# A change to a kernel

A Trainium2 kernel in raw Bass. Each change is traced through the code before it is run; then its result is given, and at the end why.

## The inputs

From the reference program:

~~~python
kernel_name = 'mk_conv_seq_d2_conv_nchw256_95fe4f'
~~~

The reference program's inputs, by name, type and shape:

~~~text
x: float32 [4, 256, 64, 64]
L0_conv_Wq: float32 [32, 256]
L0_conv_bq: float32 [32]
L0_conv_Wk: float32 [32, 256]
L0_conv_bk: float32 [32]
L0_conv_Wv: float32 [256, 256]
L0_conv_bv: float32 [256]
L0_conv_gamma: float32 [1]
L1_conv_theta_w: float32 [32, 256]
L1_conv_theta_b: float32 [32]
L1_conv_phi_w: float32 [32, 256]
L1_conv_phi_b: float32 [32]
L1_conv_g_w: float32 [128, 256]
L1_conv_g_b: float32 [128]
L1_conv_out_w: float32 [256, 128]
L1_conv_out_b: float32 [256]
L1_conv_gamma: float32 [1]
~~~

## The kernel

This version passes the check below. Parts that the changes do not touch are left out, as marked.

~~~python
from collections import namedtuple
from contextlib import ExitStack
import concourse.bass as bass
from concourse import mybir
B, C, N = 4, 256, 4096
P = 128
DK = C // 8
DV = C // 2
CT = C // P
R3 = 3 * DK
CH = 512
NCH = N // CH
SUBS = CH // P
IMG_W = 64
PW = IMG_W // 2
KT = (N // P, N // 4 // P)
KC = (N // CH, N // 4 // CH)
VT = (CT, 1)
WCOLS = 2 * R3 + C + DV
W_KQ, W_V, W_G = (0, R3), 2 * R3, 2 * R3 + C
COL_KQ, COL_BV, COL_BG, COL_BO, COL_G0, COL_G1 = (0, 1), 2, 4, 5, 7, 8
NCOLS = 9
PHASE = NCH * KT[0], NCH * KT[1]
IMAGE = sum(PHASE)
TILES = B * IMAGE
RING = 4
SRING = 3
AHEAD, SPLIT_AHEAD, SUM_AHEAD = 3, 2, 2
QSLOTS = 12
ASLOTS, PSLOTS = 4, 2
X0, X1, Y, S0, S1, S2, O0, A = range(8)
Job = namedtuple("Job", "name l b c k")
Entry = namedtuple("Entry", "place job")
def tile_no(l, b, n, t=0):
    return b * IMAGE + l * PHASE[0] + n * KT[l] + t
def tile_at(g):
    b, r = divmod(g, IMAGE)
    l = int(r >= PHASE[0])
    n, t = divmod(r - l * PHASE[0], KT[l])
    return l, b, n, t
def chunk_no(l, b, n):
    return (2 * b + l) * NCH + n
def chunk_before(l, b, n):
    k = chunk_no(l, b, n) - 1
    return (k // NCH % 2, k // (2 * NCH), k % NCH) if k >= 0 else None
def gated(l, b):
    return l == 1 or b == 0
def begin_step(h, ahead):
    l, b, _, _ = tile_at(h)
    return max(h - ahead, tile_no(l, b, 0) if gated(l, b) else 0)
def begun_at(g, ahead):
    return [h for h in range(g, min(g + ahead + 1, TILES)) if begin_step(h, ahead) == g]
def make_plan():
    before, during, bank = {}, {}, {}
    def on(job, at):
        bank[job] = at
        return job
    def maxima(l, b, n, kc, sub, at):
        return on(Job("ST", l, b, n, kc * SUBS + sub), at)
    def project0(b, c, banks):
        k, v0, v1 = banks
        return (on(Job("K0", 0, b, c, 0), k), Job("K0L", 0, b, c, 0),
                on(Job("V0", 0, b, c, 0), v0), Job("V0L", 0, b, c, 0),
                on(Job("V0", 0, b, c, 1), v1), Job("V0L", 0, b, c, 1))
    def rounding(l, b, c):
        return [Job("X", l, b, c, 0)] + [Job("XL", l, b, c, k) for k in range(CT)]
    def put(g, place, *jobs):
        for job in jobs:
            during.setdefault(g, []).append(Entry(place, job))
# ... lines 70 to 78 left out
    begin += [maxima(0, 0, 0, NCH - 1, s, (X0, O0, A, X1)[s]) for s in range(SUBS)]
    begin.append(on(Job("M", 0, 0, 0, 0), X0))
    before[0] = begin
    for b in range(B):
        more = b + 1 < B
        for n in range(NCH):
            g = tile_no(0, b, n)
            prev = chunk_before(0, b, n)
            if prev is not None:
                put(g, 1, on(Job("D2", *prev, 0), X1))
                if prev[0] == 0:
                    c, h = prev[2], g
                    put(h + 1, 1, Job("N", *prev, 0))
                    put(h + 3, 1, Job("N", *prev, 1))
                    put(h + 5, 1, Job("X", 1, b, c, 0))
                    put(h + 6, 1, Job("XL", 1, b, c, 0))
                    put(h + 8, 1, Job("XL", 1, b, c, 1))
                    put(h + 10, 1, on(Job("K1", 1, b, c, 0), X1))
                    put(h + 11, 1, Job("K1K", 1, b, c, 0), Job("K1Q", 1, b, c, 0))
                    put(h + 12, 1, Job("K1M", 1, b, c, 0), Job("K1L", 1, b, c, 0))
                    put(h + 13, 3, on(Job("G1", 1, b, c, 0), X1))
                    put(h + 15, 1, on(Job("T1", 1, b, c, 0), X1))
                    put(h + 16, 1, Job("T1L", 1, b, c, 0))
                else:
                    for k in range(CT):
                        put(g + 3 + 2 * k, 1, on(Job("Z", *prev, k), X1))
                        put(g + 3 + 1 + 2 * k, 1, Job("ZA", *prev, k))
            put(g + 22, 1, Job("XB", 0, b, n, 0))
            if n + 1 < NCH:
                steps = sorted(([(t, 3, X0) for t in range(25)]
                         + [(t, 1, X1) for t in (19, 20, 21, 22, 23, 24, 25)]), key=lambda e: e[:2])
                for i, (t, place, at) in enumerate(steps):
                    put(g + t, place, maxima(0, b, n + 1, i // SUBS, i % SUBS, at))
                put(g + 27, 1, Job("M", 0, b, n + 1, 0))
            else:
                for i, (t, place, at) in enumerate([(t, 3, X0) for t in range(28)]):
                    put(g + t, place, maxima(1, b, i // SUBS, 0, i % SUBS, at))
                if more:
                    for c in range(2):
                        put(g + 20 + 5 * c, 1, Job("X", 0, b + 1, c, 0))
                        put(g + 21 + 5 * c, 1, Job("XL", 0, b + 1, c, 0))
                        put(g + 23 + 5 * c, 1, Job("XL", 0, b + 1, c, 1))
            put(g + KT[0] - 1, 2, on(Job("D1", 0, b, n, 0), X1))
        last, c = (0, b, NCH - 1), NCH - 1
        d2 = on(Job("D2", *last, 0), X0)
        k1, g1 = on(Job("K1", 1, b, c, 0), X0), on(Job("G1", 1, b, c, 0), S0)
        t1 = on(Job("T1", 1, b, c, 0), S0)
        st = [maxima(1, b, 0, 1, s, (X1, Y, S1, S2)[s]) for s in range(SUBS)]
        m0 = on(Job("M", 1, b, 0, 0), X1)
        add = [Job("N", *last, k) for k in range(CT)]
        rnd = rounding(1, b, c)
        k1k, k1q, k1m, k1l = (Job(name, 1, b, c, 0) for name in ("K1K", "K1Q", "K1M", "K1L"))
# ... lines 131 to 194 left out
        entries.sort(key=lambda e: e.place)
    return before, during, end, bank
BEFORE, DURING, END, BANK = make_plan()
def job_order():
    for g in range(TILES):
        for job in BEFORE.get(g, ()):
            yield job
        for entry in DURING.get(g, ()):
            yield entry.job
    for job in END:
        yield job
USE, USES = {}, [0] * 8
ROUND, HIGH = {}, {}
LAST_READ = []
ROW_OF = {}
for _job in job_order():
    if _job in BANK:
        USE[_job] = USES[BANK[_job]]
        USES[BANK[_job]] += 1
    if _job.name == "X":
        ROUND[_job] = len(ROUND)
        LAST_READ.append(Job("G1", 1, _job.b, _job.c, 0) if _job.l else Job("V0", 0, _job.b, _job.c, 1))
    if _job.name in ("M", "D2") and _job not in BANK:
        ROW_OF[_job] = sum(j.name == _job.name for j in ROW_OF)
    if _job.name in ("K0", "V0", "K1Q", "K1K", "T1"):
        HIGH[_job] = len(HIGH)
LAST_MAX, LAST_ON_Y, LAST_ON = {}, {}, {}
for _job in job_order():
    if _job.name == "ST":
        LAST_MAX[_job[1:4]] = _job
    if BANK.get(_job) == Y:
        LAST_ON_Y[_job.b + 1 if _job.l else _job.b] = _job
for _g, _jobs in BEFORE.items():
    for _job in _jobs:
        if _job in BANK and BANK[_job] >= S0:
            LAST_ON[_g, BANK[_job]] = _job
def build(nc, x_d, w_d, wo_d, cols_d, y_d):
    f32, f32r = mybir.dt.float32, mybir.dt.float32r
    ALU, ACT, AX = mybir.AluOpType, mybir.ActivationFunctionType, mybir.AxisListType
    x_v = x_d.rearrange("b (t p) n -> p (b t) n", p=P)
    y_v = y_d.rearrange("b (t p) n -> p (b t) n", p=P)
    w_v = w_d.rearrange("(t p) m -> p t m", p=P)
    spill_v = nc.dram_tensor("spill", [B, C, N], f32, kind="Internal").ap().rearrange("b (t p) n -> p (b t) n", p=P)
    r_rows = nc.dram_tensor("r_rows", [2 * B * NCH, CH], f32, kind="Internal").ap()
    ctx = ExitStack()
    with ctx:
        def sb(name, shape, dt=f32):
            return ctx.enter_context(nc.sbuf_tensor(name, shape, dt))
        def pb(name):
            return ctx.enter_context(nc.psum_tensor(name, [P, CH], f32))
        def sem(name):
            return ctx.enter_context(nc.semaphore(name))
        xa = [sb(f"xa{i}", [P, CT, CH]) for i in range(ASLOTS)]
# ... lines 248 to 262 left out
        gbv = sb("gbv", [P, CT])
        cb = sb("cb", [P, CT])
        ident = sb("ident", [P, P])
        ident_r = sb("ident_r", [P, P], f32r)
        ones = sb("ones", [P, 1])
        mx0 = sb("mx0", [P, SUBS, KC[0]])
        mx1 = sb("mx1", [P, NCH, SUBS, KC[1]])
        nm_wide = sb("nm_wide", [P, SUBS, R3 + 2], f32r)
        nm_cols, nm_turned = sb("nm_cols", [P, DK], f32r), sb("nm_turned", [P, DK])
        r_cols, r_turned = sb("r_cols", [P, DK]), sb("r_turned", [P, DK])
        psums = sb("psums", [P, CH])
        rsum = sb("rsum", [P, SUBS])
        osb = sb("osb", [P, CT, CH])
        zc = sb("zc", [P, CT, CH])
        gpool = sb("gpool", [P, P])
        ppool = sb("ppool", [2 * DK, P])
        s_ps = [pb(f"s_ps{i}") for i in range(SRING)]
        o_ps = [pb(f"o_ps{i}") for i in range(2)]
        acc = pb("acc")
        aux = (pb("aux0"), pb("aux1"), o_ps[1], *s_ps, o_ps[0], acc)
# ... lines 283 to 287 left out
            sem("pool_setup"), sem("dve_setup"), sem("act_setup"), sem("pe_setup"))
        s_full, p_ready, ph_ready, pl_ready = sem("s_full"), sem("p_ready"), sem("ph_ready"), sem("pl_ready")
        av_done, acc_done = sem("av_done"), sem("acc_done")
        full = [sem(f"full{i}") for i in range(len(aux))]
        free = [sem(f"free{i}") for i in range(len(aux))]
        xh_ready, xl_ready, high_ready = sem("xh_ready"), sem("xl_ready"), sem("high_ready")
        xb_ready, x1_ready, y_ready = sem("xb_ready"), sem("x1_ready"), sem("y_ready")
        ppool_ready, key1_ready = sem("ppool_ready"), sem("key1_ready")
        mx_chain, rsum_ready, normed = sem("mx_chain"), sem("rsum_ready"), sem("normed")
        nm_turn, nm_in, r_out, r_in, scaled = (
            sem("nm_turn"), sem("nm_in"), sem("r_out"), sem("r_in"), sem("scaled"))
        r_turn = sem("r_turn")
        psums_ready, o_act, o_dve = sem("psums_ready"), sem("o_act"), sem("o_dve")
        def chunk(n):
            return slice(n * CH, (n + 1) * CH)
        def q_slot(l, b, n):
            return chunk_no(l, b, n) % QSLOTS
        def image0(b, n):
            return b * NCH + n
        def a_slot(l, b, n):
            k = chunk_no(l, b, n)
            return k % ASLOTS, k // ASLOTS
        def x_of(b, c):
            p = image0(b, c)
            if p < ASLOTS:
                return xa[p], xa_in[p], 16
            p -= ASLOTS
            return xp[p % PSLOTS], xp_in[p % PSLOTS], 16 * (p // PSLOTS + 1)
        def wait(eng, sem_, value):
            if value > 0:
                eng.wait_ge(sem_, value)
        def wait_full(eng, job):
            eng.wait_ge(full[BANK[job]], USE[job] + 1)
        def wait_free(eng, job):
            eng.wait_ge(free[BANK[job]], USE[job] + 1)
        def wait_scaled(eng, l, b, c):
            job = Job("D2", l, b, c, 0)
            if job in BANK:
                wait_free(eng, job)
            else:
                eng.wait_ge(scaled, ROW_OF[job] + 1)
        KQ_K, KQ_Q, NM = slice(0, 2 * DK), slice(2 * DK, R3), slice(R3, R3 + 2)
        K1, LK, LQ = slice(0, DK), slice(2 * DK, R3), slice(DK, 2 * DK)
        block = ctx.enter_context(nc.Block())
        @block.sync
        def _(sp):
            def load_p(p):
                b, c = divmod(p, NCH)
                dst, loaded, _ = x_of(b, c)
                sp.dma_start(dst[:, :, :], x_v[:, b * CT:(b + 1) * CT, chunk(c)]).then_inc(loaded, 16)
            def load_a(l, b, n):
                slot, _ = a_slot(l, b, n)
                source = spill_v if l else x_v
                sp.dma_start(xa[slot][:, :, :], source[:, b * CT:(b + 1) * CT, chunk(n)]).then_inc(xa_in[slot], 16)
            def store_a(l, b, n):
                slot, turn = a_slot(l, b, n)
                target = y_v if l else spill_v
                if l:
                    sp.wait_ge(y_ready, CT * image0(b, n) + CT)
                else:
                    sp.wait_ge(x1_ready, CT * image0(b, n) + CT)
                sp.dma_start(target[:, b * CT:(b + 1) * CT, chunk(n)], xa[slot][:, :, :]).then_inc(xa_out[slot], 16)
            def reload(l, b, n):
                nxt = chunk_no(l, b, n) + ASLOTS
                if nxt < B * 2 * NCH:
                    slot, turn = a_slot(l, b, n)
                    sp.wait_ge(xa_out[slot], 16 * (turn + 1))
                    if l == 0:
                        sp.wait_ge(xl_ready, CT * ROUND[Job("X", 1, b, n, 0)] + CT)
                    load_a(nxt // NCH % 2, nxt // (2 * NCH), nxt % NCH)
            def entry(job):
                name, l, b, c, k = job
                row = chunk_no(l, b, c)
                if name in ("N", "ZA") and k == CT - 1:
                    store_a(l, b, c)
                elif name == "XL" and l == 1 and k == CT - 1:
                    reload(0, b, c)
                elif name == "M" and job in ROW_OF:
                    i = ROW_OF[job]
                    sp.wait_ge(nm_turn, i + 1)
                    row = queries[NM, q_slot(l, b, c), :].bitcast(f32).rearrange("h (s i r) -> h s i r", i=SUBS, r=DK)
                    for q in range(SUBS):
                        sp.dma_start(row[:, :, q, :], nm_turned[q * DK:q * DK + 2 * SUBS, :]).then_inc(nm_in, 16)
                elif name == "D1" and Job("D2", l, b, c, 0) in ROW_OF:
                    i = ROW_OF[Job("D2", l, b, c, 0)]
                    sp.wait_ge(r_turn, i + 1)
                    out = r_rows[row].rearrange("(s i r) -> s i r", i=SUBS, r=DK)
                    for q in range(SUBS):
                        sp.dma_start(out[:, q, :], r_turned[q * DK:q * DK + SUBS, :]).then_inc(r_out, 16)
                    sp.wait_ge(r_out, 16 * SUBS * (i + 1))
                    wait(sp, scaled, i)
                    sp.dma_start(rb[:, :], r_rows[row:row + 1, :].broadcast_to([P, CH])).then_inc(r_in, 16)
            for p in range(ASLOTS + PSLOTS):
                load_p(p)
            late = {}
            with nc.allow_non_contiguous_dma(reason="rows of one value per partition"):
                for g in range(TILES):
                    for job in late.get(g, ()):
                        reload(*job[1:4])
                    for job in BEFORE.get(g, ()):
                        entry(job)
# ... lines 389 to 391 left out
                            late.setdefault(g + 2, []).append(e.job)
                for job in END:
                    entry(job)
            for slot in range(ASLOTS):
                sp.wait_ge(xa_out[slot], 16 * (B * 2 * NCH // ASLOTS))
        @block.gpsimd
        def _(pool):
            nc.gpsimd.memset(ident[:, :], 0.0).then_inc(pool_setup, 1)
            nc.gpsimd.memset(ones[:, :], 1.0)
            nc.gpsimd.memset(nm_wide[:, :, :].bitcast(f32), 0.0)
            nc.gpsimd.memset(nm_cols[:, :].bitcast(f32), 0.0)
            nc.gpsimd.memset(r_cols[:, :], 0.0)
            pool.wait_ge(pool_setup, 1)
            nc.gpsimd.affine_select(out=ident[:, :], in_=ident[:, :], compare_op=ALU.not_equal, fill=1.0,
                                    base=0, pattern=[[-1, P]], channel_multiplier=1).then_inc(pool_setup, 1)
            def split_prob(h):
                i = h % RING
                pool.wait_ge(ph_ready, h + 1)
                wait(pool, av_done, h - RING + 1)
                nc.gpsimd.tensor_tensor(out=prob_l[:, i, :], in0=prob[:, i, :], in1=prob_h[:, i, :].bitcast(f32),
                                        op=ALU.subtract).then_inc(pl_ready, 1)
            def entry(job):
                name, l, b, c, k = job
                if name == "XL":
                    r = ROUND[Job("X", l, b, c, 0)]
                    src = xa[a_slot(0, b, c)[0]] if l else x_of(b, c)[0]
                    pool.wait_ge(xh_ready, r + 1)
                    nc.gpsimd.tensor_tensor(out=xl[r % 2][:, k, :], in0=src[:, k, :],
                                            in1=xh[r % 2][:, k, :].bitcast(f32),
                                            op=ALU.subtract).then_inc(xl_ready, 1)
                elif name == "N":
                    slot, _ = a_slot(0, b, c)
                    pool.wait_ge(xb_ready, CT * image0(b, c) + CT)
                    if k == 0:
                        pool.wait_ge(normed, image0(b, c) + 1)
                    else:
                        wait_scaled(pool, 0, b, c)
                    nc.gpsimd.tensor_tensor(out=xa[slot][:, k, :], in0=osb[:, k, :], in1=xa[slot][:, k, :],
                                            op=ALU.add).then_inc(x1_ready, 1)
                elif name == "ZA":
                    slot, turn = a_slot(1, b, c)
                    pool.wait_ge(xa_in[slot], 16 * (turn + 1))
                    wait_free(pool, Job("Z", 1, b, c, k))
                    nc.gpsimd.tensor_tensor(out=xa[slot][:, k, :], in0=zc[:, k, :], in1=xa[slot][:, k, :],
                                            op=ALU.add).then_inc(y_ready, 1)
            for g in range(TILES):
                for job in BEFORE.get(g, ()):
                    entry(job)
                for h in begun_at(g, SPLIT_AHEAD):
                    split_prob(h)
                for e in DURING.get(g, ()):
                    entry(e.job)
            for job in END:
                entry(job)
        @block.scalar
        def _(act):
            act.dma_start(w_sb, w_v).then_inc(w_in, 16)
            act.dma_start(wo[:, :], wo_d).then_inc(cols_in, 16)
            act.dma_start(cols[:, :], cols_d).then_inc(cols_in, 16)
            act.wait_ge(cols_in, 32)
            for ct in range(CT):
                nc.scalar.activation(gbv[:, ct:ct + 1], cols[:, COL_BV + ct:COL_BV + ct + 1], ACT.Copy,
                                     scale=cols[:, COL_G0:COL_G0 + 1]).then_inc(act_setup, 1)
            def load_p(p):
                b, c = divmod(p, NCH)
                dst, loaded, _ = x_of(b, c)
                act.dma_start(dst[:, :, :], x_v[:, b * CT:(b + 1) * CT, chunk(c)]).then_inc(loaded, 16)
            def exps(h):
                i, s = h % RING, h % SRING
                act.wait_ge(s_full, h + 1)
                wait(act, pl_ready, h - RING + 1)
                wait(act, acc_done, h - RING + 1)
                nc.scalar.activation(prob[:, i, :], s_ps[s][:, :], ACT.Exp).then_inc(p_ready, 1)
                wait(act, av_done, h - RING + 1)
                nc.scalar.activation(prob_h[:, i, :], s_ps[s][:, :], ACT.Exp).then_inc(ph_ready, 1)
            def copy_o(l, b, n):
                act.wait_ge(av_done, tile_no(l, b, n, KT[l] - 1) + 1)
                prev = chunk_before(l, b, n)
                if prev is not None:
                    if prev[0] == 0:
                        act.wait_ge(x1_ready, CT * image0(*prev[1:]) + CT)
                    else:
                        wait_scaled(act, *prev)
                nc.scalar.activation(osb[:, 0, :], o_ps[0][:, :], ACT.Copy).then_inc(o_act, 1)
            def copy_acc(l, b, n):
                prev = chunk_before(l, b, n)
                if prev is not None:
                    wait_full(act, Job("D1", *prev, 0))
                act.wait_ge(acc_done, tile_no(l, b, n, KT[l] - 1) + 1)
                nc.scalar.activation(psums[:, :], acc[:, :], ACT.Copy).then_inc(psums_ready, 1)
            def biased(l, dst, src, rows):
                return nc.scalar.activation(dst, src, ACT.Identity, bias=cols[rows, COL_KQ[l]:COL_KQ[l] + 1])
            def entry(job):
                name, l, b, c, k = job
                bank = aux[BANK[job]] if job in BANK else None
                if name == "X":
                    r = ROUND[job]
                    if l:
                        src = xa[a_slot(0, b, c)[0]]
                        act.wait_ge(x1_ready, CT * image0(b, c) + CT)
                    else:
                        src, loaded, count = x_of(b, c)
                        act.wait_ge(loaded, count)
                    if r >= 2:
                        wait_full(act, LAST_READ[r - 2])
                    nc.scalar.activation(xh[r % 2][:, :, :], src[:, :, :], ACT.Copy).then_inc(xh_ready, 1)
                elif name == "XB":
                    slot, turn = a_slot(0, b, c)
                    act.wait_ge(xa_in[slot], 16 * (turn + 1))
                    if image0(b, c) < ASLOTS:
                        act.wait_ge(xl_ready, CT * ROUND[Job("X", 0, 0, c, 0)] + CT)
                    for ct in range(CT):
                        nc.scalar.activation(xa[slot][:, ct, :], xa[slot][:, ct, :], ACT.Identity,
                                             bias=gbv[:, ct:ct + 1]).then_inc(xb_ready, 1)
                elif name in ("K0", "K1Q"):
                    q = queries[:, q_slot(l, b, c), :]
                    if l:
                        job = Job("K1", 1, b, c, 0)
                        bank = aux[BANK[job]]
                    wait_full(act, job)
                    if l == 0:
                        biased(0, keys[0][KQ_K, chunk(c)], bank[KQ_K, :], KQ_K)
                    biased(l, q[KQ_Q, :], bank[KQ_Q, :], KQ_Q)
                    biased(l, q[0:DK, :], bank[KQ_Q, :], KQ_Q).then_inc(high_ready, 1)
                elif name == "K1K":
                    act.wait_ge(ppool_ready, image0(b, c) + 1)
                    biased(1, keys[1][KQ_K, c * P:(c + 1) * P], ppool[:, :], KQ_K).then_inc(high_ready, 1)
                elif name == "V0":
                    wait_full(act, job)
                    at = c * SUBS + 2 * k
                    nc.scalar.activation(vh[0][:, at:at + 2, :], bank[:, :].rearrange("p (t m) -> p t m", t=2),
                                         ACT.Copy).then_inc(high_ready, 1)
                    p = image0(b, c) + PSLOTS
                    if k == 1 and ASLOTS + PSLOTS <= p < B * NCH:
                        load_p(p)
                elif name == "T1":
                    wait_full(act, job)
                    nc.scalar.activation(vh[1][:, c, :], bank[:, 0:P], ACT.Copy).then_inc(high_ready, 1)
                elif name == "Z":
                    j = image0(b, c)
                    wait(act, y_ready, CT * (j - 1) + k + 1)
                    wait_full(act, job)
                    nc.scalar.activation(zc[:, k, :], bank[:, :], ACT.Identity, bias=cb[:, k:k + 1],
                                         scale=cols[:, COL_G1:COL_G1 + 1]).then_inc(free[BANK[job]], 1)
            act.wait_ge(act_setup, 2)
            act.wait_ge(dve_setup, 4)
            for g in range(TILES):
                l, b, n, t = tile_at(g)
                if t == 0 and g:
                    copy_o(*chunk_before(l, b, n))
                for job in BEFORE.get(g, ()):
# ... lines 543 to 553 left out
        def _(dve):
            nc.vector.memset(keys[0][NM, :].bitcast(f32), 1.0)
            nc.vector.memset(keys[1][NM, :].bitcast(f32), 1.0)
            dve.wait_ge(w_in, 16)
            nc.vector.tensor_copy(wh[:, :, :], w_sb).then_inc(dve_setup, 1)
            dve.wait_ge(dve_setup, 1)
            nc.vector.tensor_tensor(out=wl[:, :, :], in0=w_sb, in1=wh[:, :, :].bitcast(f32),
                                    op=ALU.subtract).then_inc(dve_setup, 1)
            dve.wait_ge(cols_in, 32)
            dve.wait_ge(pool_setup, 2)
# ... lines 564 to 567 left out
            dve.wait_ge(dve_setup, 3)
            nc.vector.tensor_scalar(cb[:, :], cb[:, :], cols[:, COL_G1:COL_G1 + 1], None,
                                    ALU.mult).then_inc(dve_setup, 1)
            def add_prob(h):
                l, b, n, t = tile_at(h)
                i = h % RING
                dve.wait_ge(p_ready, h + 1)
                if t == 0:
                    wait(dve, psums_ready, chunk_no(l, b, n))
                    if (h, A) in LAST_ON:
                        wait_free(dve, LAST_ON[h, A])
                    nc.vector.tensor_copy(acc[:, :], prob[:, i, :]).then_inc(acc_done, 1)
                else:
                    dve.wait_ge(acc_done, h)
                    nc.vector.tensor_tensor(out=acc[:, :], in0=prob[:, i, :], in1=acc[:, :],
                                            op=ALU.add).then_inc(acc_done, 1)
            def copy_o(b, n):
                dve.wait_ge(av_done, tile_no(0, b, n, KT[0] - 1) + 1)
                prev = chunk_before(0, b, n)
                if prev is not None:
                    if prev[0] == 0:
                        dve.wait_ge(x1_ready, CT * image0(*prev[1:]) + CT)
                    else:
                        wait_full(dve, Job("Z", *prev, CT - 1))
                nc.vector.tensor_copy(osb[:, 1, :], o_ps[1][:, :]).then_inc(o_dve, 1)
            def low(dst, src, scalar, hi):
                if scalar is None:
                    return nc.vector.tensor_tensor(out=dst, in0=src, in1=hi.bitcast(f32), op=ALU.subtract)
                return nc.vector.scalar_tensor_tensor(out=dst, in0=src, scalar=scalar, in1=hi.bitcast(f32),
                                                      op0=ALU.add, op1=ALU.subtract)
            def pool_max(dst, src):
                return nc.vector.tensor_reduce(
                    out=dst.rearrange("p (h w) -> p h w", w=PW),
                    in_=src.rearrange("p (h a w b) -> p h w a b", a=2, b=2, w=PW), axis=AX.XY, op=ALU.max)
            chained = [0]
            def chain(ins):
                ins.then_inc(mx_chain, 1)
                chained[0] += 1
                dve.wait_ge(mx_chain, chained[0])
            def maximum(job):
# ... lines 608 to 613 left out
                if LAST_MAX[l, b, n] != job:
                    ins.then_inc(free[BANK[job]], 1)
                    return
                chain(ins)
# ... lines 618 to 625 left out
                chain(nc.vector.tensor_copy(hi, nm))
                nc.vector.tensor_tensor(out=lo, in0=nm, in1=hi.bitcast(f32), op=ALU.subtract).then_inc(free[BANK[job]], 1)
                if rows not in BANK:
                    dve.wait_ge(free[BANK[job]], USE[job] + 1)
                    wait(dve, nm_in, 16 * SUBS * ROW_OF[rows])
                    nc.vector.transpose(out=nm_turned[:, :], in_=nm_cols[:, :].bitcast(f32)).then_inc(nm_turn, 1)
            def entry(job):
                name, l, b, c, k = job
                bank = aux[BANK[job]] if job in BANK else None
                if name == "ST":
                    maximum(job)
                elif name == "M" and job in BANK:
                    wait_full(dve, job)
                    nc.vector.tensor_copy(queries[NM, q_slot(l, b, c), :], bank[NM, :]).then_inc(
                        free[BANK[job]], 1)
                elif name == "D1":
                    wait_full(dve, job)
                    scale = Job("D2", l, b, c, 0)
                    if scale in BANK:
                        nc.vector.reciprocal(rsum[:, :], bank[:, 0:SUBS]).then_inc(free[BANK[job]], 1)
                    else:
                        nc.vector.reciprocal(r_cols[:, 0:SUBS], bank[:, 0:SUBS]).then_inc(free[BANK[job]], 1)
                        wait_free(dve, job)
                        wait(dve, r_out, 16 * SUBS * ROW_OF[scale])
                        nc.vector.transpose(out=r_turned[:, :], in_=r_cols[:, :]).then_inc(r_turn, 1)
                elif name == "D2":
                    if job in BANK:
                        wait_full(dve, job)
                        recip, done = bank, free[BANK[job]]
                    else:
                        dve.wait_ge(r_in, 16 * (ROW_OF[job] + 1))
                        recip, done = bank, scaled
                    dve.wait_ge(o_act, chunk_no(l, b, c) + 1)
                    prev = chunk_before(l, b, c)
                    if l == 0:
                        for ct in range(CT):
                            if ct == 1:
                                dve.wait_ge(o_dve, image0(b, c) + 1)
                            nc.vector.scalar_tensor_tensor(
                                out=osb[:, ct, :], in0=osb[:, ct, :], scalar=cols[:, COL_G0:COL_G0 + 1],
                                in1=recip[:, :], op0=ALU.mult, op1=ALU.mult).then_inc(
                                    normed if ct == 0 else done, 1)
                    else:
                        if prev[0] == 0:
                            dve.wait_ge(x1_ready, CT * image0(*prev[1:]) + CT)
                        else:
                            wait_full(dve, Job("Z", *prev, CT - 1))
                        nc.vector.tensor_tensor(out=osb[:, 1, :], in0=osb[:, 0, :], in1=recip[:, :],
                                                op=ALU.mult).then_inc(done, 1)
                elif name == "G1":
                    wait_full(dve, job)
                    prev = image0(b, c) - 1
                    if prev >= 0:
                        wait_full(dve, Job("T1", 1, prev // NCH, prev % NCH, 0))
                    pool_max(gpool[:, :], bank[:, :]).then_inc(free[BANK[job]], 1)
                elif name == "K1":
                    wait_full(dve, job)
                    prev = image0(b, c) - 1
                    if prev >= 0:
                        dve.wait_ge(high_ready, HIGH[Job("K1K", 1, prev // NCH, prev % NCH, 0)] + 1)
                        dve.wait_ge(key1_ready, prev + 1)
                    pool_max(ppool[:, :], bank[KQ_K, :]).then_inc(ppool_ready, 1)
                elif name == "K1M":
                    at = slice(c * P, (c + 1) * P)
                    dve.wait_ge(high_ready, HIGH[Job("K1K", 1, b, c, 0)] + 1)
                    dve.wait_ge(ppool_ready, image0(b, c) + 1)
                    low(keys[1][LK, at], ppool[K1, :], cols[K1, COL_KQ[1]:COL_KQ[1] + 1],
                        keys[1][K1, at]).then_inc(key1_ready, 1)
# ... lines 694 to 735 left out
        def _(pe):
# ... lines 737 to 756 left out
            def value(parts, l, t, ct):
                return parts[l][:, t, ct * P:(ct + 1) * P]
# ... lines 759 to 782 left out
            def conv(dst, w0, width, r):
                first = True
                pe.wait_ge(xh_ready, r + 1)
                for kt in range(CT):
                    for w in (wh, wl):
                        mm(dst, w[:, kt, w0:w0 + width], xh[r % 2][:, kt, :], start=first, stop=False)
                        first = False
                for kt in range(CT):
                    pe.wait_ge(xl_ready, CT * r + kt + 1)
                    last = mm(dst, wh[:, kt, w0:w0 + width], xl[r % 2][:, kt, :], start=False, stop=kt == CT - 1)
                return last
            def entry(job):
                if job not in BANK:
                    return
                name, l, b, c, k = job
                at, dst = BANK[job], aux[BANK[job]]
                wait(pe, free[at], USE[job])
                if at == Y and l == 1 or at == Y and b > 0:
                    pe.wait_ge(o_dve, image0(b if l else b - 1, NCH - 1) + 1)
                if at == O0 and b > 0:
                    pe.wait_ge(o_act, chunk_no(0, b - 1, NCH - 1) + 1)
                if name == "ST":
                    kc, sub = divmod(k, SUBS)
                    if l:
                        pe.wait_ge(key1_ready, image0(b, 4 * kc + 3) + 1)
                    else:
                        wait_free(pe, Job("K0", 0, b, kc, 0))
                    wait_free(pe, Job("K1" if l else "K0", l, b, c, 0))
                    last = mm(dst[:, :], queries[0:R3, q_slot(l, b, c), sub * P:(sub + 1) * P],
                              keys[l][0:R3, chunk(kc)], start=True, stop=True)
                elif name == "M":
                    wait_free(pe, LAST_MAX[l, b, c])
                    for s in range(SUBS):
                        last = mm(dst[0:R3 + 2, s * P:(s + 1) * P], nm_wide[:, s, :], ident_r[:, :], start=True, stop=True)
                elif name == "D1":
                    pe.wait_ge(psums_ready, chunk_no(l, b, c) + 1)
                    for s in range(SUBS):
                        last = mm(dst[:, s:s + 1], psums[:, s * P:(s + 1) * P], ones[:, 0:1], start=True, stop=True)
                elif name == "D2":
                    wait_free(pe, Job("D1", l, b, c, 0))
                    for s in range(SUBS):
                        last = mm(dst[:, s * P:(s + 1) * P], rsum[:, s:s + 1].broadcast_to([P, P]), ident[:, :],
                                  start=True, stop=True)
                elif name == "Z":
                    wait_scaled(pe, l, b, c)
                    last = mm(dst[:, :], wo[:, k * P:(k + 1) * P], osb[:, 1, :], start=True, stop=True)
                elif name in ("K0", "K1"):
                    last = conv(dst[0:R3, :], W_KQ[l], R3, ROUND[Job("X", l, b, c, 0)])
                elif name == "G1":
                    last = conv(dst[:, :], W_G, DV, ROUND[Job("X", 1, b, c, 0)])
                elif name == "T1":
                    wait_free(pe, Job("G1", 1, b, c, 0))
                    last = nc.tensor.transpose(dst[:, 0:P], gpool[:, :], ident[:, :])
                elif name == "V0":
                    r = ROUND[Job("X", 0, b, c, 0)]
                    pe.wait_ge(xl_ready, CT * r + CT)
                    for i in range(2):
                        pos = slice((2 * k + i) * P, (2 * k + i + 1) * P)
                        part = dst[:, i * C:(i + 1) * C]
                        first = True
                        for kt in range(CT):
                            for w in (wh, wl):
                                mm(part, xh[r % 2][:, kt, pos], w[:, kt, W_V:W_V + C], start=first, stop=False)
                                first = False
                        for kt in range(CT):
                            last = mm(part, xl[r % 2][:, kt, pos], wh[:, kt, W_V:W_V + C], start=False,
                                      stop=kt == CT - 1)
                last.then_inc(full[at], 1)
            for g in range(TILES):
                l, b, n, t = tile_at(g)
                entries = DURING.get(g, ())
                def entries_at(place):
                    for e in entries:
                        if e.place == place:
                            entry(e.job)
# ... lines 858 to 873 left out
def kernel(x, L0_conv_Wq, L0_conv_bq, L0_conv_Wk, L0_conv_bk, L0_conv_Wv, L0_conv_bv, L0_conv_gamma,
# ... lines 875 to 879 left out
    def stacked(k, q, axis):
        return np.concatenate([np.asarray(k), np.asarray(k), np.asarray(q)], axis=axis)
# ... lines 882 to 899 left out
    ins = [nc.dram_tensor(k, a.shape, f32, kind="ExternalInput").ap() for k, a in arrays.items()]
    y = nc.dram_tensor("y", (B, C, N), f32, kind="ExternalOutput").ap()
# ... lines 902 to 905 left out
~~~

## The check

Each version is built for the chip and then run in the instruction-level simulator with its race detector on. The run must end, and the outputs must be finite and agree with the reference within bounds. A version can fail by a data race, a semaphore race, a deadlock, NaN or inf, wrong values, a read of memory that it has not written, or a refusal by the build. The simulator fills memory that was never written with NaN and refuses most reads of bytes that still belong to an earlier tile.

## Change 1, to the kernel above

~~~diff
--- before.py
+++ after.py
@@ -43,6 +43,8 @@
 def chunk_before(l, b, n):
     k = chunk_no(l, b, n) - 1
     return (k // NCH % 2, k // (2 * NCH), k % NCH) if k >= 0 else None
+def wide(l, b, n):
+    return l == 0 and n < NCH - 1
 def gated(l, b):
     return l == 1 or b == 0
 def begin_step(h, ahead):
@@ -85,9 +87,14 @@
             g = tile_no(0, b, n)
             prev = chunk_before(0, b, n)
             if prev is not None:
-                put(g, 1, on(Job("D2", *prev, 0), X1))
+                if wide(*prev):
+                    for k in range(SUBS):
+                        put(g + k, 1, Job("R", *prev, k))
+                    put(g + SUBS, 1, Job("D2", *prev, 0))
+                else:
+                    put(g, 1, on(Job("D2", *prev, 0), X1))
                 if prev[0] == 0:
-                    c, h = prev[2], g
+                    c, h = prev[2], g + SUBS
                     put(h + 1, 1, Job("N", *prev, 0))
                     put(h + 3, 1, Job("N", *prev, 1))
                     put(h + 5, 1, Job("X", 1, b, c, 0))
@@ -105,8 +112,8 @@
                         put(g + 3 + 1 + 2 * k, 1, Job("ZA", *prev, k))
             put(g + 22, 1, Job("XB", 0, b, n, 0))
             if n + 1 < NCH:
-                steps = sorted(([(t, 3, X0) for t in range(25)]
-                         + [(t, 1, X1) for t in (19, 20, 21, 22, 23, 24, 25)]), key=lambda e: e[:2])
+                steps = sorted(([(t, 3 if t else 1, X0) for t in range(25)]
+                         + [(t, 1, X1) for t in (6, 8, 21, 22, 23, 24, 25)]), key=lambda e: e[:2])
                 for i, (t, place, at) in enumerate(steps):
                     put(g + t, place, maxima(0, b, n + 1, i // SUBS, i % SUBS, at))
                 put(g + 27, 1, Job("M", 0, b, n + 1, 0))
@@ -118,6 +125,8 @@
                         put(g + 20 + 5 * c, 1, Job("X", 0, b + 1, c, 0))
                         put(g + 21 + 5 * c, 1, Job("XL", 0, b + 1, c, 0))
                         put(g + 23 + 5 * c, 1, Job("XL", 0, b + 1, c, 1))
+            if wide(0, b, n):
+                put(g + KT[0] - SUM_AHEAD, 3, Job("PL", 0, b, n, 0))
             put(g + KT[0] - 1, 2, on(Job("D1", 0, b, n, 0), X1))
         last, c = (0, b, NCH - 1), NCH - 1
         d2 = on(Job("D2", *last, 0), X0)
@@ -214,7 +223,7 @@
     if _job.name == "X":
         ROUND[_job] = len(ROUND)
         LAST_READ.append(Job("G1", 1, _job.b, _job.c, 0) if _job.l else Job("V0", 0, _job.b, _job.c, 1))
-    if _job.name in ("M", "D2") and _job not in BANK:
+    if _job.name in ("M", "D2") and _job not in BANK and not (_job.name == "D2" and wide(*_job[1:4])):
         ROW_OF[_job] = sum(j.name == _job.name for j in ROW_OF)
     if _job.name in ("K0", "V0", "K1Q", "K1K", "T1"):
         HIGH[_job] = len(HIGH)
@@ -235,7 +244,6 @@
     y_v = y_d.rearrange("b (t p) n -> p (b t) n", p=P)
     w_v = w_d.rearrange("(t p) m -> p t m", p=P)
     spill_v = nc.dram_tensor("spill", [B, C, N], f32, kind="Internal").ap().rearrange("b (t p) n -> p (b t) n", p=P)
-    r_rows = nc.dram_tensor("r_rows", [2 * B * NCH, CH], f32, kind="Internal").ap()
     ctx = ExitStack()
     with ctx:
         def sb(name, shape, dt=f32):
@@ -269,8 +277,8 @@
         mx1 = sb("mx1", [P, NCH, SUBS, KC[1]])
         nm_wide = sb("nm_wide", [P, SUBS, R3 + 2], f32r)
         nm_cols, nm_turned = sb("nm_cols", [P, DK], f32r), sb("nm_turned", [P, DK])
-        r_cols, r_turned = sb("r_cols", [P, DK]), sb("r_turned", [P, DK])
-        psums = sb("psums", [P, CH])
+        psums, psums_l = sb("psums", [P, CH], f32r), sb("psums_l", [P, CH], f32r)
+        ones_r = sb("ones_r", [P, P], f32r)
         rsum = sb("rsum", [P, SUBS])
         osb = sb("osb", [P, CT, CH])
         zc = sb("zc", [P, CT, CH])
@@ -294,9 +302,8 @@
         xb_ready, x1_ready, y_ready = sem("xb_ready"), sem("x1_ready"), sem("y_ready")
         ppool_ready, key1_ready = sem("ppool_ready"), sem("key1_ready")
         mx_chain, rsum_ready, normed = sem("mx_chain"), sem("rsum_ready"), sem("normed")
-        nm_turn, nm_in, r_out, r_in, scaled = (
-            sem("nm_turn"), sem("nm_in"), sem("r_out"), sem("r_in"), sem("scaled"))
-        r_turn = sem("r_turn")
+        nm_turn, nm_in = sem("nm_turn"), sem("nm_in")
+        low_sums, inverted = sem("low_sums"), sem("inverted")
         psums_ready, o_act, o_dve = sem("psums_ready"), sem("o_act"), sem("o_dve")
         def chunk(n):
             return slice(n * CH, (n + 1) * CH)
@@ -321,11 +328,7 @@
         def wait_free(eng, job):
             eng.wait_ge(free[BANK[job]], USE[job] + 1)
         def wait_scaled(eng, l, b, c):
-            job = Job("D2", l, b, c, 0)
-            if job in BANK:
-                wait_free(eng, job)
-            else:
-                eng.wait_ge(scaled, ROW_OF[job] + 1)
+            wait_free(eng, Job("D1" if wide(l, b, c) else "D2", l, b, c, 0))
         KQ_K, KQ_Q, NM = slice(0, 2 * DK), slice(2 * DK, R3), slice(R3, R3 + 2)
         K1, LK, LQ = slice(0, DK), slice(2 * DK, R3), slice(DK, 2 * DK)
         block = ctx.enter_context(nc.Block())
@@ -368,15 +371,6 @@
                     row = queries[NM, q_slot(l, b, c), :].bitcast(f32).rearrange("h (s i r) -> h s i r", i=SUBS, r=DK)
                     for q in range(SUBS):
                         sp.dma_start(row[:, :, q, :], nm_turned[q * DK:q * DK + 2 * SUBS, :]).then_inc(nm_in, 16)
-                elif name == "D1" and Job("D2", l, b, c, 0) in ROW_OF:
-                    i = ROW_OF[Job("D2", l, b, c, 0)]
-                    sp.wait_ge(r_turn, i + 1)
-                    out = r_rows[row].rearrange("(s i r) -> s i r", i=SUBS, r=DK)
-                    for q in range(SUBS):
-                        sp.dma_start(out[:, q, :], r_turned[q * DK:q * DK + SUBS, :]).then_inc(r_out, 16)
-                    sp.wait_ge(r_out, 16 * SUBS * (i + 1))
-                    wait(sp, scaled, i)
-                    sp.dma_start(rb[:, :], r_rows[row:row + 1, :].broadcast_to([P, CH])).then_inc(r_in, 16)
             for p in range(ASLOTS + PSLOTS):
                 load_p(p)
             late = {}
@@ -398,9 +392,9 @@
         def _(pool):
             nc.gpsimd.memset(ident[:, :], 0.0).then_inc(pool_setup, 1)
             nc.gpsimd.memset(ones[:, :], 1.0)
+            nc.gpsimd.memset(ones_r[:, :].bitcast(f32), 1.0)
             nc.gpsimd.memset(nm_wide[:, :, :].bitcast(f32), 0.0)
             nc.gpsimd.memset(nm_cols[:, :].bitcast(f32), 0.0)
-            nc.gpsimd.memset(r_cols[:, :], 0.0)
             pool.wait_ge(pool_setup, 1)
             nc.gpsimd.affine_select(out=ident[:, :], in_=ident[:, :], compare_op=ALU.not_equal, fill=1.0,
                                     base=0, pattern=[[-1, P]], channel_multiplier=1).then_inc(pool_setup, 1)
@@ -478,7 +472,10 @@
                 if prev is not None:
                     wait_full(act, Job("D1", *prev, 0))
                 act.wait_ge(acc_done, tile_no(l, b, n, KT[l] - 1) + 1)
-                nc.scalar.activation(psums[:, :], acc[:, :], ACT.Copy).then_inc(psums_ready, 1)
+                if not wide(l, b, n):
+                    wait(act, y_ready, CT * (image0(b, n) - 1 if l else NCH * b) + 1 if b or n and l else 0)
+                nc.scalar.activation(psums[:, :] if wide(l, b, n) else zc[:, 0, :], acc[:, :],
+                                     ACT.Copy).then_inc(psums_ready, 1)
             def biased(l, dst, src, rows):
                 return nc.scalar.activation(dst, src, ACT.Identity, bias=cols[rows, COL_KQ[l]:COL_KQ[l] + 1])
             def entry(job):
@@ -530,6 +527,7 @@
                 elif name == "Z":
                     j = image0(b, c)
                     wait(act, y_ready, CT * (j - 1) + k + 1)
+                    wait_full(act, Job("D1", 1, b, c, 0))
                     wait_full(act, job)
                     nc.scalar.activation(zc[:, k, :], bank[:, :], ACT.Identity, bias=cb[:, k:k + 1],
                                          scale=cols[:, COL_G1:COL_G1 + 1]).then_inc(free[BANK[job]], 1)
@@ -574,6 +572,9 @@
                 dve.wait_ge(p_ready, h + 1)
                 if t == 0:
                     wait(dve, psums_ready, chunk_no(l, b, n))
+                    prev = chunk_before(l, b, n)
+                    if prev is not None and wide(*prev):
+                        dve.wait_ge(low_sums, prev[1] * (NCH - 1) + prev[2] + 1)
                     if (h, A) in LAST_ON:
                         wait_free(dve, LAST_ON[h, A])
                     nc.vector.tensor_copy(acc[:, :], prob[:, i, :]).then_inc(acc_done, 1)
@@ -638,23 +639,27 @@
                     wait_full(dve, job)
                     nc.vector.tensor_copy(queries[NM, q_slot(l, b, c), :], bank[NM, :]).then_inc(
                         free[BANK[job]], 1)
-                elif name == "D1":
+                elif name == "PL":
+                    dve.wait_ge(psums_ready, chunk_no(l, b, c) + 1)
+                    nc.vector.tensor_tensor(out=psums_l[:, :], in0=acc[:, :], in1=psums[:, :].bitcast(f32),
+                                            op=ALU.subtract).then_inc(low_sums, 1)
+                elif name == "D1" and not wide(l, b, c):
                     wait_full(dve, job)
-                    scale = Job("D2", l, b, c, 0)
-                    if scale in BANK:
-                        nc.vector.reciprocal(rsum[:, :], bank[:, 0:SUBS]).then_inc(free[BANK[job]], 1)
-                    else:
-                        nc.vector.reciprocal(r_cols[:, 0:SUBS], bank[:, 0:SUBS]).then_inc(free[BANK[job]], 1)
-                        wait_free(dve, job)
-                        wait(dve, r_out, 16 * SUBS * ROW_OF[scale])
-                        nc.vector.transpose(out=r_turned[:, :], in_=r_cols[:, :]).then_inc(r_turn, 1)
+                    nc.vector.reciprocal(rsum[:, :], bank[:, 0:SUBS]).then_inc(free[BANK[job]], 1)
+                elif name == "R":
+                    sums = Job("D1", l, b, c, 0)
+                    bank = aux[BANK[sums]]
+                    wait_full(dve, sums)
+                    at = slice(k * P, (k + 1) * P)
+                    nc.vector.reciprocal(bank[:, at], bank[:, at]).then_inc(inverted, 1)
                 elif name == "D2":
                     if job in BANK:
                         wait_full(dve, job)
                         recip, done = bank, free[BANK[job]]
                     else:
-                        dve.wait_ge(r_in, 16 * (ROW_OF[job] + 1))
-                        recip, done = bank, scaled
+                        sums = Job("D1", l, b, c, 0)
+                        dve.wait_ge(inverted, SUBS * (b * (NCH - 1) + c + 1))
+                        recip, done = aux[BANK[sums]], free[BANK[sums]]
                     dve.wait_ge(o_act, chunk_no(l, b, c) + 1)
                     prev = chunk_before(l, b, c)
                     if l == 0:
@@ -816,8 +821,12 @@
                         last = mm(dst[0:R3 + 2, s * P:(s + 1) * P], nm_wide[:, s, :], ident_r[:, :], start=True, stop=True)
                 elif name == "D1":
                     pe.wait_ge(psums_ready, chunk_no(l, b, c) + 1)
-                    for s in range(SUBS):
-                        last = mm(dst[:, s:s + 1], psums[:, s * P:(s + 1) * P], ones[:, 0:1], start=True, stop=True)
+                    if wide(l, b, c):
+                        mm(dst[:, :], ones_r[:, :], psums[:, :], start=True, stop=False)
+                        pe.wait_ge(low_sums, b * (NCH - 1) + c + 1)
+                        last = mm(dst[:, :], ones_r[:, :], psums_l[:, :], start=False, stop=True)
+                    for s in range(0 if wide(l, b, c) else SUBS):
+                        last = mm(dst[:, s:s + 1], zc[:, 0, s * P:(s + 1) * P], ones[:, 0:1], start=True, stop=True)
                 elif name == "D2":
                     wait_free(pe, Job("D1", l, b, c, 0))
                     for s in range(SUBS):
~~~

### Trace

1. The diff, hunk by hunk.
- `wide(l, b, n)`: true for layer 0, chunks 0 to 6.
- Plan: for a wide `prev`, four `R` jobs at g..g+3 and a bankless `D2` at g+4. The follow-up jobs start from `h = g + SUBS`. The first X0 maximum moves to place 1, and two X1 maxima move to t = 6 and 8. New `PL` at g+30, place 3.
- `ROW_OF` leaves out the wide `D2` jobs. `r_rows`, `r_cols`, `r_turned`, `r_out`, `r_in`, `r_turn` and `scaled` go. `psums` becomes f32r; `psums_l`, `ones_r`, `low_sums` and `inverted` arrive.
- `wait_scaled` waits on `free` of `D1` (wide) or `D2`.
- SP loses its `D1` branch. Pool memsets `ones_r`.
- `copy_acc` writes `psums` or `zc[:, 0, :]`, with a new wait on `y_ready`. `Z` gains `wait_full` of `D1`.
- DVE: `add_prob` waits `low_sums`; `PL`, `R`, `D1` and `D2` are changed.
- PE `D1`: two f32r matmuls if wide, otherwise `zc` against `ones`.

2. Maxima count. t = 0..24 gives 25 entries, and (6, 8, 21, 22, 23, 24, 25) gives 7, 32 in all. That is NCH * SUBS = 32. The last is at t = 25 and `M` is at g+27, so the maxima precede it.

3. Bank X1 after a wide chunk. `D1` is put at g+31, place 2. In the next chunk, if it is one of 1 to 6, come `R` at 0..3, `D2` at 4, `ST` at 6 and 8, `K1` at 14, `G1` at 17, `T1` at 19 and `ST` from 21. Is `free[X1]` raised exactly once for the use by `D1`? The DVE branch `elif name == "D1" and not wide(l, b, c)` skips its increment. `D2` uses `done = free[BANK[sums]]` only at ct = 1, through `normed if ct == 0 else done`. That is one increment. The PE's `ST` at t = 6 waits `wait(pe, free[at], USE[job])`, so it writes X1 only after both reads of the reciprocals.

4. `inverted`. Does the threshold match? `R` for (0,0,0) gives 4, and `D2` waits 4*(0+0+1) = 4. For (0,0,6) it is 28. For (0,1,0) it is 4*(7+0+1) = 32, and 28+4 = 32 have been made. `R` itself waits `wait_full(dve, sums)`. Each in-place reciprocal covers 128 fp32 columns of PSUM on the Vector engine, which the Trainium skill's "PSUM — Partial Sum Buffer" page allows for reads and for 4-byte writes. The four slices are disjoint.

5. Low part of the sums. `PL` waits `psums_ready` at chunk_no+1, so ScalarE's read of `acc` has ended before DVE reads that bank. PE's second matmul waits `low_sums` at b*7+c+1: 1 for (0,0,0), 7 for (0,0,6), 8 for (0,1,0). `psums_l` is rewritten one chunk later, after `R` on the same DVE queue has waited for `full` of the earlier `D1`. `psums` is protected by `wait_full(act, Job("D1", *prev, 0))`. No unordered overwrite is found.

6. Can `PL` come too late for `add_prob`? `begun_at` puts the next chunk's first tile, h = g+32, at DVE step g+30, the same step as `PL`. `add_prob(g+32)` waits `low_sums`. If the DVE loop ran its sums before its place-3 entries, it would stop on itself. That loop lies in the left-out lines 694 to 735, so this stays undecided.

7. `ones_r`. Who writes it before PE reads it? Pool's memset stands ahead of the `affine_select` that brings `pool_setup` to 2, which DVE waits for in its setup. The PE's own setup waits are left out. `ones` has the same place in the order. It is [P, P] f32r, and as stationary operand it makes all 128 output rows the column sums, one full bank of 512 fp32, start then stop.

8. `N` at k = 1 uses `wait_scaled`, now `free` of `D1` for a wide chunk. It is satisfied after `D2`'s ct = 1, which is the write of `osb[:, 1, :]`. For k = 0, `normed` at image0+1 is met by `D2`'s ct = 0. Both hold.

9. The new wait in `copy_acc` for a non-wide chunk is `wait(act, y_ready, CT * (image0(b, n) - 1 if l else NCH * b) + 1 if b or n and l else 0)`. How does it parse? The outer conditional chooses between `CT * (...) + 1` and 0; the inner one chooses `image0 - 1` for l = 1 and `NCH * b` for l = 0. `y_ready` is raised only by Pool's `ZA`, twice per layer-1 chunk.
- (0,0,7): b = 0 and l = 0, so the value is 0 and there is no wait. `zc` has no earlier user.
- (1,0,0): n = 0 and b = 0, so the value is 0. `zc[:, 0, :]` was last read by `D1` of (0,0,7), and `wait_full` covers it.
- (1,0,1): 2*0+1 = 1, met by `ZA` k = 0 of image 0, the last reader of that half of `zc`.
- (1,0,7): 2*6+1 = 13, met by `ZA` k = 0 of image 6.
- (0,1,7): the inner value is NCH * 1 = 8, so the wait is 2*8+1 = 17.

10. Can 17 be reached at (0,1,7)? All of batch 0's layer 1 gives 8 chunks * 2 = 16. The 17th increment is `ZA` for (1,1,0), k = 0. It does `wait_free(pool, Job("Z", 1, b, c, k))`. `Z` does `wait_full(act, Job("D1", 1, b, c, 0))`, and PE's `D1` for (1,1,0) waits `psums_ready` at chunk_no(1,1,0)+1 = 25. Chunk (0,1,7) has number 2*8+7 = 23, so its own `copy_acc` makes `psums_ready` 24. The 25th increment needs it first, whatever the placement of `copy_acc` on ACT. The cycle is: `copy_acc(0,1,7)` -> `ZA(1,1,0)` -> `Z` -> `D1(1,1,0)` -> `psums_ready` 25 -> `copy_acc(0,1,7)`. It closes on every schedule.

11. Could the parse in step 9 be wrong so that the `+ 1` falls away for l = 0? The parentheses enclose only `image0(b, n) - 1 if l else NCH * b`, so `+ 1` applies to both arms. The last reader to wait for is `ZA` k = 0 of image 7, which is count 15; 17 is past even the total of 16. The helper `wait` passes the positive value on to `wait_ge`, so the suspicion stands.

12. Remaining place: `Z` with its new wait. For (1,0,0), `D1` reads `zc[:, 0, :]` on PE and `Z` k = 0 overwrites it only after `full` of `D1`. `copy_acc` of the next chunk waits for `ZA` k = 0, so no race is visible in batch 0. Should `copy_acc` of the next chunk stand before `Z` on ACT, that would be a stop too, not a race; those lines are left out.

13. Weighing. Batch 0 shows no fault in the printed lines. The undecided order in step 6 would also end as a stop. The certain fault comes in batch 1: at its last layer-0 chunk ScalarE waits for `y_ready` 17 while 16 is all that can have been made. The forecast is that the run stops for ever there, with ACT blocked and PE, DVE and Pool blocked behind it.

Verdict before the run: it deadlocks (chance of passing: 3 in 100).

### Result

The version deadlocked.

~~~text
DeadlockException: Deadlock detected!
simulate(): machine quiescent with 30 timeline(s) still parked — deadlock:
  Core 0: ACT waits for PL, PL waits for DVE, DVE waits for PE, PE waits for ACT.
  Core 0: ACT is stuck at I-9180 (Activation, kernel.py:477): y
~~~

## Trying a fix

Steps 9 to 11 found this fault. `kernel.py:477` is the activation in `copy_acc`, and the text cut after "y" is likely `y_ready`, wanted at 17 for (0,1,7) with 16 reachable. The repair can name `ZA` k = 0 of image `NCH * b - 1`, count 15.

~~~diff
--- before.py
+++ after.py
@@ -474,5 +474,5 @@
                 act.wait_ge(acc_done, tile_no(l, b, n, KT[l] - 1) + 1)
                 if not wide(l, b, n):
-                    wait(act, y_ready, CT * (image0(b, n) - 1 if l else NCH * b) + 1 if b or n and l else 0)
+                    wait(act, y_ready, CT * ((image0(b, n) if l else NCH * b) - 1) + 1 if b or n and l else 0)
                 nc.scalar.activation(psums[:, :] if wide(l, b, n) else zc[:, 0, :], acc[:, :],
                                      ACT.Copy).then_inc(psums_ready, 1)
~~~

For l = 0 the waits become 15, 31 and 47 for b = 1, 2 and 3. Each is raised by the last Pool read of `zc[:, 0, :]` in the batch before, placed near the start of the current batch, long before chunk 7 ends. For l = 1 nothing changes. The buffer stays guarded, and batch 0 shows that the layer-1 order can run. What remains is a race or wrong value that only shows in later batches. Chance of passing: 86 in 100.

The patched version passed the check.

The run confirms the threshold 15 for (0,1,7): it can be reached, and the detector found no race on `zc`. It leaves the left-out lines unread, and the patched version was not run on a chip. The patch cures the fault. It waits for exactly the last reader of `zc[:, 0, :]` and gives up no part of the change. The forecast's remark that batch 0 shows the layer-1 order can run rests partly on left-out lines.

## Why change 1 failed

The code decides this case: a semaphore wait can end only if every increment it counts can be made without the waiting instruction. Before the change `copy_acc` wrote only `psums`, and `wait_full` of the previous `D1` covered its reader. The change put non-wide sums into `zc[:, 0, :]`, which Pool's `ZA` also reads.

A chip would hang too (not run): the hang page of the Trainium skill names unsatisfiable semaphore waits as a cause.

The trace in hindsight. The forecast was right. Steps 9 and 10 decided it: the parse giving 17, the 16 increments available, and the need for `psums_ready` 25 while chunk 23 has yet to give 24. Recounted, these hold, as do 15 in step 11 and 13 in step 9. The message has ACT waiting for Pool, and `y_ready` is the only semaphore that `copy_acc` waits on and Pool raises. The message's cycle runs from ACT through Pool, DVE and PE back to ACT, so it is not the route that step 10 writes; where Pool, DVE and PE stood is not printed, and step 10's chain holds as a dependency all the same.

Steps 6, 7 and 12 left doubts that rest on left-out lines: `add_prob` against `PL`, the PE's setup wait for `ones_r`, and `copy_acc` against `Z` on ACT. The patched version keeps all of those and passed, so none of them fails the check.

To carry over. When a change adds a wait on a semaphore counted across batches, compute its threshold at the first and last chunk of the second batch too, and check that every increment it counts can happen without the waiting instruction.
